# Folding the per-query decay term into the key-term matmul, with contraction rows filled by DMA each step

A Trainium2 kernel in raw Bass, reviewed for correctness before it was run.

## The reference

~~~python
import numpy as np
import jax
import jax.numpy as jnp
def _softmax(x, axis=-1):
    return jax.nn.softmax(x, axis=axis)
def _gelu(x):
    return jax.nn.gelu(x, approximate=True)
def _silu(x):
    return jax.nn.silu(x)
def _sigmoid(x):
    return jax.nn.sigmoid(x)
def _layernorm(x, axis=-1, eps=1e-05):
    m = jnp.mean(x, axis=axis, keepdims=True)
    v = jnp.var(x, axis=axis, keepdims=True)
    return (x - m) / jnp.sqrt(v + eps)
def _scatter_add(tgt, idx, src, axis=0):
    return tgt.at[idx].add(src)
def _segment_sum(src, seg, n):
    return jax.ops.segment_sum(src, seg, n)
kernel_name = 'mk_decoder_preln_d1_seqx_r4_d82642'
def setup_inputs(seed: int=0):
    np.random.seed(seed)
    _w = jnp.asarray
    def _rec_inputs():
        import jax
        import jax.numpy as jnp
        _rk = jax.random.key(seed)
        x = -0.0005207 + 1.001 * jax.random.normal(jax.random.fold_in(_rk, 1), (128, 128, 256), jnp.float32)
        _lenS = 128 - jax.random.randint(jax.random.fold_in(_rk, 7), (128,), 0, max(1, 128 // 4) + 1, jnp.int32)
        _lenS2 = 128 - jax.random.randint(jax.random.fold_in(_rk, 8), (128,), 0, max(1, 128 // 4) + 1, jnp.int32)
        _ctx_1024P = jax.random.normal(jax.random.fold_in(_rk, 11), (128, 16, 256), jnp.float32)
        _ctx_1024c = jax.random.dirichlet(jax.random.fold_in(_rk, 511), 0.3 * jnp.ones((16,), jnp.float32), (128, 128))
        _ctx_1024t = jnp.einsum('bsk,bkd->bsd', _ctx_1024c, _ctx_1024P)
        _ctx_1024t = _ctx_1024t * jax.lax.rsqrt(jnp.mean(jnp.square(_ctx_1024t)) + 1e-12) * 0.953939
        ctx_1024 = -0.000514642 + 1.00011 * (_ctx_1024t + 0.3 * jax.random.normal(jax.random.fold_in(_rk, 611), (128, 128, 256), jnp.float32))
        return (x, ctx_1024)
    x, ctx_1024 = _rec_inputs()
    def _L0_attn_setup():
        import jax, jax.numpy as jnp
        import numpy as np
        SPS_AMPLIFY = 1.5
        SPS_DAMPEN = 0.3
        SPS_DEEP_QUESTION = 0.1
        SPS_EXCLAIM = 0.85
        SPS_QUESTION = 0.25
        SPS_SUPER_EXCLAIM = 0.95
        B, S, D = (4, 512, 256)
        NUM_HEADS = 16
        HEAD_DIM = D // NUM_HEADS
        SCALE = HEAD_DIM ** (-0.5)
        def sps_pro(x):
            xn = jax.nn.sigmoid(x)
            mult = jnp.where(xn > SPS_SUPER_EXCLAIM, 2.0, jnp.where(xn > SPS_EXCLAIM, SPS_AMPLIFY, jnp.where(xn < SPS_DEEP_QUESTION, 0.1, jnp.where(xn < SPS_QUESTION, SPS_DAMPEN, 1.0))))
            return x * mult
        key = jax.random.key(seed)
        k0, k1, k2, k3, k4 = jax.random.split(key, 5)
        s = 1.0 / np.sqrt(D)
        return {'x': jax.random.normal(k0, (B, S, D), dtype=jnp.float32), 'W_qkv': jax.random.uniform(k1, (D, 3 * D), dtype=jnp.float32, minval=-s, maxval=s), 'b_qkv': jax.random.uniform(k2, (3 * D,), dtype=jnp.float32, minval=-s, maxval=s), 'W_proj': jax.random.uniform(k3, (D, D), dtype=jnp.float32, minval=-s, maxval=s), 'b_proj': jax.random.uniform(k4, (D,), dtype=jnp.float32, minval=-s, maxval=s)}
    _L0_attn_all = _L0_attn_setup()
    _L0_attn_in = {k: v for k, v in _L0_attn_all.items() if k in ('W_qkv', 'b_qkv', 'W_proj', 'b_proj')}
    del _L0_attn_all
    def _L0_xattn_setup():
        import jax, jax.numpy as jnp
        import numpy as np
        DIM = 256
        HEADS = 8
        HEAD_DIM = DIM // HEADS
        TAU = HEAD_DIM ** 0.5
        BS, SEQ = (1, 512)
        key = jax.random.key(seed)
        kq, kk, kv, kb = jax.random.split(key, 4)
        q = jax.random.normal(kq, (BS, SEQ, DIM), jnp.float32)
        k = jax.random.normal(kk, (BS, SEQ, DIM), jnp.float32)
        v = jax.random.normal(kv, (BS, SEQ, DIM), jnp.float32)
        Wi_w = jnp.zeros((HEADS, 3 * DIM), jnp.float32)
        Wi_b = 0.1 * jax.random.normal(kb, (HEADS,), jnp.float32)
        Wf_w = jnp.zeros((HEADS, 3 * DIM), jnp.float32)
        Wf_b = jnp.linspace(3.0, 6.0, HEADS, dtype=jnp.float32)
        gn_w = jnp.ones((DIM,), jnp.float32)
        gn_b = jnp.zeros((DIM,), jnp.float32)
        return {'q': q, 'k': k, 'v': v, 'Wi_w': Wi_w, 'Wi_b': Wi_b, 'Wf_w': Wf_w, 'Wf_b': Wf_b, 'gn_w': gn_w, 'gn_b': gn_b}
    _L0_xattn_all = _L0_xattn_setup()
    _L0_xattn_in = {k: v for k, v in _L0_xattn_all.items() if k in ('Wi_w', 'Wi_b', 'Wf_w', 'Wf_b', 'gn_w', 'gn_b')}
    del _L0_xattn_all
    def _L0_ffn_setup():
        import jax, jax.numpy as jnp
        import numpy as np
        LORA_DIM = 16
        LORA_TOKEN_INDEX = 1
        B, S, D, H = (4, 512, 256, 1024)
        key = jax.random.key(seed)
        ks = jax.random.split(key, 6)
        x = jax.random.normal(ks[0], (B, S, D), dtype=jnp.float32)
        W1 = jax.random.normal(ks[1], (H, D), dtype=jnp.float32) * 0.02
        b1 = jnp.zeros((H,), dtype=jnp.float32)
        W2 = jax.random.normal(ks[2], (D, H), dtype=jnp.float32) * 0.02
        b2 = jnp.zeros((D,), dtype=jnp.float32)
        scale = jnp.asarray(0.001, dtype=jnp.float32)
        return {'x': x, 'W1': W1, 'b1': b1, 'W2': W2, 'b2': b2, 'scale': scale}
    _L0_ffn_all = _L0_ffn_setup()
    _L0_ffn_in = {k: v for k, v in _L0_ffn_all.items() if k in ('W1', 'b1', 'W2', 'b2', 'scale')}
    del _L0_ffn_all
    return {'x': x, 'ctx_1024': ctx_1024, 'L0_attn_W_qkv': _L0_attn_in['W_qkv'], 'L0_attn_b_qkv': _L0_attn_in['b_qkv'], 'L0_attn_W_proj': _L0_attn_in['W_proj'], 'L0_attn_b_proj': _L0_attn_in['b_proj'], 'L0_xattn_Wi_w': _L0_xattn_in['Wi_w'], 'L0_xattn_Wi_b': _L0_xattn_in['Wi_b'], 'L0_xattn_Wf_w': _L0_xattn_in['Wf_w'], 'L0_xattn_Wf_b': _L0_xattn_in['Wf_b'], 'L0_xattn_gn_w': _L0_xattn_in['gn_w'], 'L0_xattn_gn_b': _L0_xattn_in['gn_b'], 'L0_ffn_W1': _L0_ffn_in['W1'], 'L0_ffn_b1': _L0_ffn_in['b1'], 'L0_ffn_W2': _L0_ffn_in['W2'], 'L0_ffn_b2': _L0_ffn_in['b2'], 'L0_ffn_scale': _L0_ffn_in['scale']}
def reference(x, ctx_1024, L0_attn_W_qkv, L0_attn_b_qkv, L0_attn_W_proj, L0_attn_b_proj, L0_xattn_Wi_w, L0_xattn_Wi_b, L0_xattn_Wf_w, L0_xattn_Wf_b, L0_xattn_gn_w, L0_xattn_gn_b, L0_ffn_W1, L0_ffn_b1, L0_ffn_W2, L0_ffn_b2, L0_ffn_scale):
    import jax
    import jax.numpy as jnp
    def _L0_attn_ref(x, W_qkv, b_qkv, W_proj, b_proj):
        import jax, jax.numpy as jnp
        import numpy as np
        SPS_AMPLIFY = 1.5
        SPS_DAMPEN = 0.3
        SPS_DEEP_QUESTION = 0.1
        SPS_EXCLAIM = 0.85
        SPS_QUESTION = 0.25
        SPS_SUPER_EXCLAIM = 0.95
        B, S, D = (4, 512, 256)
        NUM_HEADS = 16
        HEAD_DIM = D // NUM_HEADS
        SCALE = HEAD_DIM ** (-0.5)
        def sps_pro(x):
            xn = jax.nn.sigmoid(x)
            mult = jnp.where(xn > SPS_SUPER_EXCLAIM, 2.0, jnp.where(xn > SPS_EXCLAIM, SPS_AMPLIFY, jnp.where(xn < SPS_DEEP_QUESTION, 0.1, jnp.where(xn < SPS_QUESTION, SPS_DAMPEN, 1.0))))
            return x * mult
        qkv = jnp.einsum('bsd,de->bse', x, W_qkv) + b_qkv
        q, k, v = jnp.split(qkv, 3, axis=-1)
        attn = jnp.einsum('bsd,btd->bst', q, k) * SCALE
        attn = sps_pro(attn)
        attn = jax.nn.softmax(attn, axis=-1)
        out = jnp.einsum('bst,btd->bsd', attn, v)
        out = jnp.einsum('bsd,de->bse', out, W_proj) + b_proj
        return out
    def _L0_xattn_ref(q, k, v, Wi_w, Wi_b, Wf_w, Wf_b, gn_w, gn_b):
        import jax, jax.numpy as jnp
        import numpy as np
        DIM = 256
        HEADS = 8
        HEAD_DIM = DIM // HEADS
        TAU = HEAD_DIM ** 0.5
        BS, SEQ = (1, 512)
        bs, seq, dim = q.shape
        gate_in = jnp.concatenate([q, k, v], axis=-1)
        itilde = jnp.einsum('bsd,hd->bhs', gate_in, Wi_w) + Wi_b[None, :, None]
        ftilde = jnp.einsum('bsd,hd->bhs', gate_in, Wf_w) + Wf_b[None, :, None]
        csum = jnp.cumsum(jax.nn.log_sigmoid(ftilde), axis=-1)
        Fmat = csum[..., :, None] - csum[..., None, :]
        mask = jnp.tril(jnp.ones((seq, seq), dtype=bool))
        F_act = jnp.where(mask, Fmat, -jnp.inf)
        Dtilde = F_act + itilde[..., None, :]
        max_d = jnp.max(Dtilde, axis=-1, keepdims=True)
        D = jnp.exp(Dtilde - max_d)
        qh = q.reshape(bs, seq, HEADS, HEAD_DIM).transpose(0, 2, 1, 3)
        kh = k.reshape(bs, seq, HEADS, HEAD_DIM).transpose(0, 2, 1, 3)
        vh = v.reshape(bs, seq, HEADS, HEAD_DIM).transpose(0, 2, 1, 3)
        Ctilde = jnp.einsum('bhid,bhjd->bhij', qh, kh) * D / TAU
        maxit = jnp.maximum(jnp.abs(jnp.sum(Ctilde, axis=-1, keepdims=True)), jnp.exp(-max_d))
        Htilde = jnp.einsum('bhij,bhjd->bhid', Ctilde, vh) / (maxit + 1e-06)
        x = Htilde.transpose(0, 2, 1, 3).reshape(bs * seq, HEADS, HEAD_DIM)
        mean = jnp.mean(x, axis=-1, keepdims=True)
        var = jnp.var(x, axis=-1, keepdims=True)
        xn = (x - mean) / jnp.sqrt(var + 1e-05)
        out = xn.reshape(bs * seq, DIM) * gn_w + gn_b
        return out.reshape(bs, seq, DIM)
    def _L0_ffn_ref(x, W1, b1, W2, b2, scale):
        import jax, jax.numpy as jnp
        import numpy as np
        LORA_DIM = 16
        LORA_TOKEN_INDEX = 1
        B, S, D, H = (4, 512, 256, 1024)
        Bx, Sx, Dx = x.shape
        Hx = W1.shape[0]
        lt = jax.lax.dynamic_slice_in_dim(x, LORA_TOKEN_INDEX, LORA_DIM, axis=1)
        even = lt[:, ::2, :]
        odd = lt[:, 1::2, :]
        m1 = (even[:, :4, :, None] * odd[:, :4, None, :]).reshape(Bx, Hx, Dx)
        m2 = (even[:, 4:, :, None] * odd[:, 4:, None, :]).reshape(Bx, Dx, Hx)
        h = jnp.einsum('bsd,hd->bsh', x, W1) + scale * jnp.einsum('bsd,bhd->bsh', x, m1) + b1
        h = jax.nn.gelu(h, approximate=False)
        out = jnp.einsum('bsh,oh->bso', h, W2) + scale * jnp.einsum('bsh,boh->bso', h, m2) + b2
        return out
    x = x + _L0_attn_ref(_layernorm(x, axis=-1), L0_attn_W_qkv, L0_attn_b_qkv, L0_attn_W_proj, L0_attn_b_proj)
    x = x + _L0_xattn_ref(_layernorm(x, axis=-1), ctx_1024, ctx_1024, L0_xattn_Wi_w, L0_xattn_Wi_b, L0_xattn_Wf_w, L0_xattn_Wf_b, L0_xattn_gn_w, L0_xattn_gn_b)
    x = x + _L0_ffn_ref(_layernorm(x, axis=-1), L0_ffn_W1, L0_ffn_b1, L0_ffn_W2, L0_ffn_b2, L0_ffn_scale)
    return x
_drawn_inputs = setup_inputs
def setup_inputs(seed=0):
    import zlib
    import numpy as np
    out = dict(_drawn_inputs(seed))
    spreads = {'L0_xattn_Wi_w': (0.0, 0.1),
     'L0_xattn_Wf_w': (0.0, 0.1),
     'L0_xattn_gn_w': (1.0, 0.2),
     'L0_xattn_gn_b': (0.0, 0.1),
     'L0_ffn_b1': (0.0, 0.365),
     'L0_ffn_b2': (0.0, 0.1)}
    factors = {'L0_xattn_Wi_b': 64.0}
    for name, (base, spread) in spreads.items():
        noise = np.random.default_rng([zlib.crc32(name.encode()), seed]).standard_normal(out[name].shape)
        drawn = base * np.exp(spread * noise) if base else spread * noise
        out[name] = jnp.asarray(drawn.astype(out[name].dtype))
    for name, factor in factors.items():
        out[name] = (out[name] * factor).astype(out[name].dtype)
    return out
~~~

## The kernel before

This version passed the check below.

Parts that the change does not touch are left out, as marked.

~~~python
from contextlib import ExitStack
import math
import numpy as np
import concourse.bass as bass
from concourse import mybir
F32 = mybir.dt.float32
BF16 = mybir.dt.bfloat16
F32R = mybir.dt.float32r
ACT = mybir.ActivationFunctionType
ALU = mybir.AluOpType
AX_X = mybir.AxisListType.X
P = 128
D = 256
S = 128
G = 4
N = G * S
KD = D // P
HID = 1024
KH = HID // P
HEADS = 8
HD = D // HEADS
R = 4
CB = 4
U = D // CB
EPS = 1e-5
SCALE = (D // 16) ** -0.5
TAU = math.sqrt(HD)
LN_TAU = math.log(TAU)
BIAS_ROW = R
ORDER = (0, 2, 4, 6, 1, 3, 5, 7)
CLAMP = 1e12
BANDS = (-math.log(9.0), -math.log(3.0), math.log(17.0 / 3.0), math.log(19.0))
EXP_SET = "natural_log_exp_and_others"
# ... lines 34 to 53 left out
def build(nc, x, ctx_in, W_qkv, b_qkv, W_proj, b_proj, Wi_w, Wi_b, Wf_w, Wf_b, gn_w, gn_b,
          W1, b1, W2, b2, scale, out):
    NG = x.shape[0] // G
    STEPS = NG + 2
    LAST = STEPS - 1
    ctx = ExitStack()
    with ctx:
        def sb(name, shape, dt=F32):
            return ctx.enter_context(nc.sbuf_tensor(name, shape, dt))
        def sem(name):
            return ctx.enter_context(nc.semaphore(name))
# ... lines 65 to 90 left out
        bias_row = sb("bias_row", [P, 1])
        pick = sb("pick", [96, 32], BF16)
        ident_h = sb("ident_h", [P, P], BF16)
        later = sb("later", [P, P], BF16)
        onehot = sb("onehot", [P, HEADS, 32])
        sel_i = sb("sel_i", [P, 32])
        sel_f = sb("sel_f", [P, 32])
# ... lines 98 to 102 left out
        xn1T = sb("xn1T", [P, KD, N])
        qT = sb("qT", [P, KD, N])
        rowterm = sb("rowterm", [P, G])
        sc = sb("sc", [P, N])
        band_a = sb("band_a", [P, N])
        band_b = sb("band_b", [P, N])
        y = sb("y", [P, N])
        nmx = sb("nmx", [P, G])
        psums = sb("psums", [P, G])
        rinv = sb("rinv", [P, G])
        PT = sb("PT", [P, N])
        pxT = sb("pxT", [P, KD, N])
        x2 = sb("x2", [P, G, D])
        xn2 = sb("xn2", [P, G, D])
        xn2T = sb("xn2T", [P, KD, N])
        QKs = sb("QKs", [P, G, HEADS, P])
        ctxn = sb("ctxn", [P, G, D])
        ctxT = sb("ctxT", [P, KD, N])
        hmean = sb("hmean", [P, G * HEADS])
        vc = sb("vc", [P, G, D])
        xg = sb("xg", [P, G, D])
        gate = sb("gate", [P, P])
        gabs = sb("gabs", [P, P])
        lsig = sb("lsig", [P, P])
        csum = sb("csum", [P, P])
        acs = sb("acs", [32, 2 * P])
        am = sb("am", [32, 2, P])
        amr = sb("amr", [32, 2, P])
        am2 = sb("am2", [32, 2, P], BF16)
        parts = sb("parts", [96, 2, P], BF16)
        em = sb("em", [P, P])
        emT = sb("emT", [P, 32])
        dx = [qT[:, i, :] for i in range(2)]
        C = sb("C", [P, 2, HEADS, P])
        HS = sb("HS", [P, 2, 3 * P])
        HT = sb("HT", [P, 2, 3 * P])
        sq = sb("sq", [P, D])
        v32 = sb("v32", [P, G * HEADS])
        cden = sb("cden", [P, G * HEADS])
        harg = sb("harg", [P, G * HEADS])
        hrs0 = sb("hrs0", [P, G * HEADS])
        htmp = sb("htmp", [P, G * HEADS])
        hrs = sb("hrs", [P, G * HEADS])
        Ng = sb("Ng", [P, G, D])
        x3 = xg
        xn3 = sb("xn3", [P, G, D])
        xn3T = sb("xn3T", [P, KD, N])
        xn3h = sb("xn3h", [P, KD, N], F32R)
        xn3l = sb("xn3l", [P, KD, N], F32R)
        Z = sb("Z", [P, KD, R, 32])
        Zo = sb("Zo", [P, KD, 32])
        E = sb("E", [P, P])
        T = sb("T", [P, 2, N])
        Ev = sb("Ev", [P, D])
        gT = sb("gT", [P, N])
        hs_all = sb("hs_all", [P, KH, N])
        ot = sb("ot", [P, G, D])
        stat = [sb(f"stat{i}", [P, G, 6]) for i in range(3)]
        mean = [sb(f"mean{i}", [P, G]) for i in range(3)]
# ... lines 162 to 167 left out
        def bank(name):
            return ctx.enter_context(nc.psum_tensor(name, [P, 512], F32))
        TAB = [bank("TA"), bank("TB")]
        UAB = [bank("UA"), bank("UB")]
        DD = bank("DD")
        QQ = bank("QQ")
        PV = bank("PV")
        GT = bank("GT")
        UP = UAB + [PV, TAB[1]]
        QKB = [TAB[0], QQ, GT, DD]
        DB = [DD, QQ]
        PB = [PV, UAB[1]]
        OB = [UAB[0], UAB[0], UAB[1], UAB[0]]
        w1n = [xn3T[:, :, :].rearrange("p a b -> p (a b)").rearrange("p (q d) -> p q d", q=4), vc[:, :, :]]
        w2n = [t[:, :, :].rearrange("p a b -> p (a b)") for t in (ctxT, qT)]
        stage = QKs[:, :, :, :].rearrange("p a b c -> p (a b c)")
        wn = stage[:, 0:1536].rearrange("p (k e) -> p k e", k=KD)
        wT = stage[:, 1536:3072].rearrange("p (w k d) -> p w k d", w=3, k=KD)
        wp = stage[:, 3072:3584].rearrange("p (k o) -> p k o", k=KD)
        bB = stage[:, 3584:4096].rearrange("p (w k n) -> p w k n", w=2, k=KD)
        bcol = sb("bcol", [P, 6])
        wgn = xn1T[:, 0, :].rearrange("p n -> p n")
        wg3 = xn2T[:, :, :].rearrange("p a b -> p (a b)")[0:16, 0:3 * D]
        bp_b = sc[:, 0:D]
        w1p = [t[:, 2 * j:2 * j + 2, :].rearrange("p a b -> p (a b)") for t in (Ng, ot) for j in range(2)]
        w2p = [C[:, 0, 4 * j:4 * j + 4, :].rearrange("p a b -> p (a b)") for j in range(2)] + [pxT[:, j, :] for j in range(2)]
        s_load_a = sem("attention_weights_loaded")
        s_load = sem("other_weights_loaded")
        s_gbias = sem("gate_biases_loaded")
        s_ident = sem("ident_made")
        s_zero = sem("zeroed")
        s_idz = sem("ident_step")
        s_set_pe = sem("setup_pe")
        s_set_v = sem("setup_dve")
        s_pre_a = sem("first_log")
        x_loaded = per_step("x_loaded", 16, 16)
        ctx_loaded = per_step("ctx_loaded", 16, 16)
        e_loaded = per_step("e_loaded", 16, 16)
        ev_loaded = per_step("ev_loaded", R * G * 16)
        stored = per_step("stored", 16)
        xn1T_mm = per_step("xn1T_mm", 2, 2)
        ctxT_mm = per_step("ctxT_mm", 2, 2)
        xn2T_mm = per_step("xn2T_mm", 2)
        qT_mm = per_step("qT_mm", 2, 2)
        gate_mm = per_step("gate_mm", 1)
        xn3T_mm = per_step("xn3T_mm", 2)
        score_mm = per_step("score_mm", 1)
        gram_mm = per_step("gram_mm", 1)
        up_mm = per_step("up_mm", KH)
        sel_mm = per_step("sel_mm", 1)
        PT_mm = per_step("PT_mm", 1)
        px_mm = per_step("px_mm", 2)
        wv_mm = per_step("wv_mm", 2)
        em_mm = per_step("em_mm", 1)
        d_mm = per_step("d_mm", 2 * G)
        qk_mm = per_step("qk_mm", 2)
        pv_mm = per_step("pv_mm", G)
        ht_mm = per_step("ht_mm", G)
        down_mm = per_step("down_mm", G)
        gT_mm = per_step("gT_mm", 1)
        adapt_mm = per_step("adapt_mm", G)
        xn1T_ok = per_step("xn1T_ok", 2, 2)
        ctxT_ok = per_step("ctxT_ok", 2, 2)
        xn2T_ok = per_step("xn2T_ok", 2)
        qT_ok = per_step("qT_ok", 2, 2)
        xn3T_ok = per_step("xn3T_ok", 2)
        xn3h_ok = per_step("xn3h_ok", 2)
        sc_ok = per_step("sc_ok", 1)
        QKs_ok = per_step("QKs_ok", 8)
        h_ok = per_step("h_ok", KH)
# ... lines 238 to 260 left out
        acs_ok = per_step("acs_ok", 1)
        parts_ok = per_step("parts_ok", 1)
        md_ok = per_step("md_ok", 1)
        emT_ok = per_step("emT_ok", 1)
# ... lines 265 to 279 left out
        o_g = out.rearrange("(g b) s d -> g s b d", b=G)
        row = lambda a: a.rearrange("(o n) -> o n", o=1).broadcast_to([P, a.shape[0]])
        block = ctx.enter_context(nc.Block())
        @block.sync
        def _(sp):
            def load(dst, src, signal=s_load):
                sp.dma_start(dst, src, allow_slow_non_contiguous=True).then_inc(signal, 16)
            sp.dma_start(xin[:, :, :], x_g[0]).then_inc(x_loaded.h, 16)
            load(wn, W_qkv.rearrange("(k p) e -> p k e", p=P), s_load_a)
            load(wp, W_proj.rearrange("(k p) o -> p k o", p=P), s_load_a)
# ... lines 290 to 299 left out
            load(gnw_b[:, :], row(gn_w))
            load(gnb_b[:, :], row(gn_b))
            load(sc_b[:, :], row(scale))
            sp.dma_start(ctxn[:, :, :], c_g[0]).then_inc(ctx_loaded.h, 16)
            sp.wait_ge(s_zero, 1)
            for b in range(G):
                for t, w in enumerate((Wi_b, Wf_b)):
                    load(gbias[32 * b + 8 * t:32 * b + 8 * t + 8, 0:1], w.rearrange("(n o) -> n o", o=1), s_gbias)
            load(Ev[BIAS_ROW:BIAS_ROW + 1, :], b2.rearrange("(o n) -> o n", o=1), s_gbias)
            def e_rows(it):
                sp.wait_ge(up_mm.h, up_mm.at(it, KH))
                sp.wait_ge(xn_ok[2].h, xn_ok[2].at(it, 1))
                sp.dma_start(E[0::4, :], xn3[1:2 * R:2, :, :].rearrange("r b (j c) -> r (b j) c", j=2))\
                  .then_inc(e_loaded.h, 16)
            e_rows(-1)
            def ev_rows(it):
                sp.wait_ge(adapt_mm.h, adapt_mm.at(it, 0))
                for r in range(R):
                    for b in range(G):
                        sp.dma_start(Ev[8 * b + r::32, r * U:(r + 1) * U],
                                     xn3[9 + 2 * r:10 + 2 * r, b, :].rearrange("o (c u) -> o c u", c=CB))\
                          .then_inc(ev_loaded.h, 16)
            def step(it, nxt, cur, f):
                ev_rows(it)
                sp.wait_ge(xb_ok.h, xb_ok.at(it, 1))
                sp.dma_start(xin[:, :, :], x_g[nxt]).then_inc(x_loaded.h, 16)
                sp.wait_ge(ctxT_mm.h, ctxT_mm.at(it, 0))
                sp.wait_ge(vc_ok.h, vc_ok.at(it, 1))
                sp.dma_start(ctxn[:, :, :], c_g[cur]).then_inc(ctx_loaded.h, 16)
                e_rows(it)
                sp.wait_ge(ot_ok.h, ot_ok.at(it, G))
                sp.dma_start(o_g[f], ot[:, :, :]).then_inc(stored.h, 16)
            for it in range(2):
                step(it, min(it + 1, NG - 1), it, 0)
            with sp.Fori(2, NG - 1) as it:
                step(it, it + 1, it, it - 2)
            for it in range(NG - 1, LAST):
                step(it, NG - 1, min(it, NG - 1), it - 2)
            ev_rows(LAST)
            sp.wait_ge(ot_ok.h, ot_ok.at(LAST, G))
            sp.dma_start(o_g[NG - 1], ot[:, :, :]).then_inc(stored.h, 16)
            sp.wait_ge(x_loaded.h, x_loaded.at(LAST, 0))
            sp.wait_ge(e_loaded.h, e_loaded.at(LAST, 0))
            sp.wait_ge(ctx_loaded.h, ctx_loaded.at(LAST, 0))
            sp.wait_ge(stored.h, stored.at(STEPS, 0))
        @block.gpsimd
        def _(pool):
            for c in opened:
                pool.sem_inc(c.h, 1)
            pool.memset(ident[:, :], 0.0).then_inc(s_idz, 1)
            pool.memset(sel_i[:, :], 0.0)
            pool.memset(ident_h[:, :], 0.0)
            pool.memset(later[:, :], 0.0)
            pool.memset(sel_f[:, :], 0.0)
            pool.memset(sel_nf[:, :], 0.0)
            pool.memset(pick[:, :], 0.0)
            pool.memset(onehot[:, :, :], 0.0).then_inc(s_idz, 1)
            pool.wait_ge(s_idz, 2)
            pool.affine_select(out=ident[:, :], in_=ident[:, :], compare_op=ALU.not_equal, fill=1.0,
                               base=0, pattern=[[-1, P]], channel_multiplier=1).then_inc(s_ident, 1)
            for t, base, val in ((sel_i, 0, 1.0), (sel_f, -8, 1.0), (sel_nf, -8, -1.0)):
                v = t[:, :].rearrange("p (b h) -> p b h", b=G)
                pool.affine_select(out=v, in_=v, compare_op=ALU.not_equal, fill=val, base=base,
                                   pattern=[[-32, G], [-1, 8]], channel_multiplier=1)
            pool.affine_select(out=pick[0:32, :], in_=pick[0:32, :], compare_op=ALU.not_equal, fill=1.0,
                               base=0, pattern=[[-1, 32]], channel_multiplier=1)
            pool.affine_select(out=ident_h[:, :], in_=ident_h[:, :], compare_op=ALU.not_equal, fill=1.0,
                               base=0, pattern=[[-1, P]], channel_multiplier=1)
            pool.affine_select(out=later[:, :], in_=later[:, :], compare_op=ALU.is_ge, fill=-1e30,
                               base=0, pattern=[[1, P]], channel_multiplier=-1)
            pool.memset(onehot[:, 0:4, 0:1], 1.0)
# ... lines 371 to 389 left out
            def step(it):
# ... lines 391 to 393 left out
                pool.wait_ge(xn3l_ok.h, xn3l_ok.at(it, 2))
                pool.tensor_tensor(xg[:, :, :], x2[:, :, :], gnb_b[:, :].unsqueeze(1).broadcast_to([P, G, D]),
                                   ALU.add).then_inc(xg_ok.h, 1)
                pool.wait_ge(x_loaded.h, x_loaded.at(it, 0))
                pool.wait_ge(xn_ok[1].h, xn_ok[1].at(it, 0))
                pool.wait_ge(xg_ok.h, xg_ok.at(it, 1))
                pool.tensor_tensor(x2[:, :, :], xin[:, :, :], cvp[:, :].unsqueeze(1).broadcast_to([P, G, D]),
                                   ALU.add).then_inc(xb_ok.h, 1)
                pool.wait_ge(hmean_ok.h, hmean_ok.at(it, 0))
                pool.wait_ge(pv_mm.h, pv_mm.at(it, 0))
                pool.tensor_tensor(vc[:, :, :].rearrange("p b (h d) -> p (b h) d", h=HEADS),
                                   ctxn[:, :, :].rearrange("p b (h d) -> p (b h) d", h=HEADS),
                                   hmean[:, :].unsqueeze(2).broadcast_to([P, G * HEADS, HD]),
                                   ALU.subtract).then_inc(vc_ok.h, 1)
                for b in range(G):
# ... lines 409 to 413 left out
        def _(act):
# ... lines 415 to 434 left out
            def evac_xn2T(it):
                for c in range(KD):
                    act.wait_ge(xn2T_mm.h, xn2T_mm.at(it, c + 1))
                    if c == 0:
                        act.wait_ge(gate_mm.h, gate_mm.at(it, 0))
                        act.wait_ge(qk_mm.h, qk_mm.at(it, 0))
                    act.activation(xn2T[:, c, :], DB[1 - c][:, :], ACT.Copy).then_inc(xn2T_ok.h, 1)
            def evac_ctxT(it):
                evac(it, ctxT_mm, ctxT_ok, [QQ, DD], ctxT, [qk_mm])
# ... lines 444 to 451 left out
            evac_qT(-1, 1)
            def step(it, last=False):
                a.start(it)
                for c in range(KD):
# ... lines 456 to 494 left out
                act.preload_act_table_set(EXP_SET)
                def dexp(b, hf):
                    act.wait_ge(d_mm.h, d_mm.at(it, 2 * b + hf + 1))
                    act.wait_ge(c_ok.h, c_ok.at(it, max(2 * b + hf - 1, 0)))
                    act.activation(dx[hf], DB[hf][:, :], ACT.Exp)\
                        .then_inc(dexp_ok.h, 1)
                def hs(b):
# ... lines 502 to 558 left out
            with act.Fori(0, LAST) as it:
                step(it)
            step(LAST, last=True)
        @block.vector
        def _(dve):
            v = v_chain
            setup = [0]
            def done(ins):
                setup[0] += 1
                ins.then_inc(s_set_v, 1)
# ... lines 569 to 597 left out
            dve.wait_ge(x_loaded.h, 16)
            ln_stats(0, xin, done)
            dve.wait_ge(rs0_ok[0].h, 1)
            ln_scale(0, done)
            ln_apply(0, xin, xn1)
            dve.wait_ge(s_load_a, 16 * LOADS_A)
            done(dve.tensor_copy(bB, bcol[:, 2:6].rearrange("p (w k) -> p w k", w=2).unsqueeze(3)
                                 .broadcast_to([P, 2, KD, P])))
            done(dve.tensor_tensor(wgn[0:16, 0:D], wg3[:, D:2 * D], wg3[:, 2 * D:3 * D], ALU.add))
            n = 0
            for w in range(3):
                n += 1
                dve.wait_ge(s_set_pe, n)
                done(dve.tensor_copy(wT[:, w, :, :].rearrange("p k d -> p (k d)"), TAB[w % 2][:, :]))
            for k in range(KD):
                n += 1
                dve.wait_ge(s_set_pe, n)
                done(dve.tensor_copy(A_w[:, k, :], UAB[k][:, 0:D]))
            for k in range(KD):
                n += 1
                dve.wait_ge(s_set_pe, n)
                done(dve.tensor_copy(Wvp[:, k, :], UAB[k][:, 0:D]))
            n += 1
            dve.wait_ge(s_set_pe, n)
            done(dve.tensor_scalar(wrow[:, :], DD[:, 0:D], SCALE, None, ALU.mult))
            done(dve.tensor_tensor(cvp[:, :], DD[:, D:2 * D], bp_b, ALU.add))
            done(dve.tensor_copy(cq[:, :], QQ[:, 0:KD]))
            done(dve.tensor_scalar(c0[:, :], QQ[:, KD:KD + 1], SCALE, None, ALU.mult))
            dve.wait_ge(s_load, 16 * LOADS)
            for i in range(4):
                done(dve.tensor_copy(
                    w1p[i].rearrange("p (q c u) -> p q c u", q=4, c=2),
                    w1n[i % 2].rearrange("p q (u c) -> p q c u", c=CB)[:, :, 2 * (i // 2):2 * (i // 2) + 2, :]))
            for i in range(4):
                for o in range(KD):
                    done(dve.tensor_copy(w2p[i][:, o * D:(o + 1) * D].rearrange("p (c u) -> p c u", c=CB),
                                         w2n[o][:, i * D:(i + 1) * D].rearrange("p (u c) -> p c u", c=CB)))
            n += 1
            dve.wait_ge(s_set_pe, n)
            dve.wait_ge(s_zero, 1)
            done(dve.tensor_reduce(own_t[:, :], sel_t[:, :, :], AX_X, ALU.add))
            done(dve.tensor_reduce(own_g[:, :], sel_g[:, :, :], AX_X, ALU.add))
            done(dve.tensor_scalar(own_g[:, :], own_g[:, :], sc_b[:, 0:1], bias_row[:, 0:1], ALU.mult, ALU.add))
            dve.wait_ge(s_gbias, 16 * (2 * G + 1))
            done(dve.tensor_copy(WgT[:, :, 0:16], PV[:, 0:64].rearrange("p (k n) -> p k n", k=4)))
            done(dve.tensor_copy(pick[32:64, :], pick[0:32, :]))
            done(dve.tensor_copy(pick[64:96, :], pick[0:32, :]))
            for i in range(4):
                n += 1
                dve.wait_ge(s_set_pe, n)
                half = slice((i % 2) * 512, (i % 2) * 512 + 512)
                src = TAB[i % 2][:, :].rearrange("p (r u c) -> p r u c", r=2, c=CB)
                hi, lo = (w[:, i // 2, half].rearrange("p (r c u) -> p r u c", r=2, c=CB) for w in (W1h, W1l))
                done(dve.tensor_copy(hi, src))
                done(dve.tensor_tensor(lo, src, hi.bitcast(F32), ALU.subtract))
            for i in range(4):
                n += 1
                dve.wait_ge(s_set_pe, n)
                src = TAB[i % 2][:, :].rearrange("p (k o) -> p k o", k=2)
                done(dve.tensor_copy(W2f[:, 2 * i:2 * i + 2, :], src))
            def value_means(it, link):
                dve.wait_ge(ctx_loaded.h, ctx_loaded.at(it, 16))
                dve.wait_ge(vc_ok.h, vc_ok.at(it, 1))
                link(dve.tensor_reduce(hmean[:, :], ctxn[:, :, :].rearrange("p b (h d) -> p (b h) d", h=HEADS),
                                       AX_X, ALU.add))
                dve.tensor_scalar(hmean[:, :], hmean[:, :], 1.0 / HD, None, ALU.mult).then_inc(hmean_ok.h, 1)
            def row_terms(it, link):
                for b in range(G):
                    product = (sc, band_a)[b // 2][:, (b % 2) * D:(b % 2) * D + D]
                    ins = dve.tensor_tensor_reduce(product, xn1[:, b, :], wrow[:, :], 1.0, 0.0, ALU.mult, ALU.add,
                                                   rowterm[:, b:b + 1])
                link(ins)
                dve.tensor_scalar(rowterm[:, :], rowterm[:, :], c0[:, 0:1], None, ALU.add).then_inc(rowterm_ok.h, 1)
            value_means(-1, done)
            assert setup[0] == SETUP_V, setup[0]
            def step(it, last=False):
                v.start(it)
                link = lambda ins: v.link(dve, ins)
                dve.wait_ge(xn3T_ok.h, xn3T_ok.at(it, 2))
                tokens = xn3T[:, :, :].rearrange("p k (b s) -> p k b s", b=G)
                for k in range(KD):
                    ins = dve.tensor_scalar(Z[:, k, :, 0:32:4].rearrange("p r (b j) -> p r b j", j=2),
                                            tokens[:, k, :, 2:2 + 2 * R:2].rearrange("p b r -> p r b")
                                            .unsqueeze(3).broadcast_to([P, R, G, 2]),
                                            sc_b[:, 0:1], None, ALU.mult)
                ins.then_inc(z_ok.h, 1)
# ... lines 684 to 694 left out
                for j in range(2):
                    dve.tensor_tensor(T[:, j, :].rearrange("p (b s) -> p b s", b=G),
                                      GT[:, :].rearrange("p (b s) -> p b s", b=G),
                                      own_t[:, G * j:G * j + G].unsqueeze(2).broadcast_to([P, G, S]),
                                      ALU.mult).then_inc(t_ok.h, 1)
                if not last:
# ... lines 701 to 707 left out
                if not last:
# ... lines 709 to 735 left out
                    dve.wait_ge(v.h, v.upto(neg))
                    hi = v.mark(dve.tensor_copy(parts[0:32, :, :], am[:, :, :]))
                    dve.wait_ge(v.h, v.upto(scores))
                    top = v.mark(dve.tensor_reduce(nmx[:, :], y[:, :].rearrange("p (b t) -> p b t", b=G), AX_X, ALU.max))
                    dve.wait_ge(v.h, v.upto(hi))
                    rest = v.mark(dve.tensor_tensor(amr[:, :, :], am[:, :, :], parts[0:32, :, :], ALU.subtract))
                    dve.wait_ge(v.h, v.upto(top))
                    dve.tensor_scalar(nmx[:, :], nmx[:, :], -1.0, None, ALU.mult).then_inc(y_ok.h, 1)
                    dve.wait_ge(v.h, v.upto(rest))
                    link(dve.tensor_copy(am2[:, :, :], amr[:, :, :]))
                    dve.tensor_copy(parts[32:64, :, :], am2[:, :, :])
                    dve.tensor_tensor(parts[64:96, :, :], amr[:, :, :], am2[:, :, :], ALU.subtract)\
                       .then_inc(parts_ok.h, 1)
                def o_out(b):
                    dve.wait_ge(adapt_mm.h, adapt_mm.at(it, b + 1))
# ... lines 751 to 753 left out
                def gT_copy():
                    dve.wait_ge(gT_mm.h, gT_mm.at(it, 1))
                    dve.wait_ge(adapt_mm.h, adapt_mm.at(it, 0))
                    dve.scalar_tensor_tensor(gT[:, :].rearrange("p (b s) -> p b s", b=G),
                                             GT[:, :].rearrange("p (b s) -> p b s", b=G), bias_row[:, 0:1],
                                             own_g[:, :].unsqueeze(2).broadcast_to([P, G, S]),
                                             ALU.add, ALU.mult).then_inc(gT_ok.h, 1)
                if last:
# ... lines 762 to 764 left out
                    return
                def weigh_qk(b, hf):
                    k = 2 * b + hf
                    dve.wait_ge(dexp_ok.h, dexp_ok.at(it, k + 1))
                    dve.wait_ge(QKs_ok.h, QKs_ok.at(it, 4 * (b // 2) + 4))
                    dve.wait_ge(pv_mm.h, pv_mm.at(it, max(b - 1, 0)))
                    dve.tensor_tensor(C[:, b % 2, 4 * hf:4 * hf + 4, :].rearrange("p h i -> p (h i)"), dx[hf],
                                      QKs[:, b, 4 * hf:4 * hf + 4, :].rearrange("p h i -> p (h i)"), ALU.mult)\
                        .then_inc(c_ok.h, 1)
                def head_sums(b):
# ... lines 775 to 781 left out
                    dve.wait_ge(sq_ok.h, sq_ok.at(it, b + 1))
                    dve.tensor_reduce(v32[:, 8 * b:8 * b + 8], sq[:, :].rearrange("p (h d) -> p h d", h=HEADS),
                                      AX_X, ALU.add).then_inc(hred_ok.h, 1)
                def add_x2(b):
# ... lines 786 to 832 left out
                dve.wait_ge(ng_ok.h, ng_ok.at(it, G))
                heads = Ng[:, :, :].rearrange("p b (h d) -> p (b h) d", h=HEADS)
                normed = v.mark(dve.tensor_tensor(heads, heads, hrs[:, :].unsqueeze(2).broadcast_to(
                    [P, G * HEADS, HD]), ALU.mult))
                dve.wait_ge(xg_ok.h, xg_ok.at(it, 1))
                dve.wait_ge(v.h, v.upto(normed))
# ... lines 839 to 860 left out
            with dve.Fori(0, LAST) as it:
                step(it)
            step(LAST, last=True)
        @block.tensor
        def _(pe):
# ... lines 866 to 921 left out
            for i in range(4):
                pe.wait_ge(s_set_v, V_W1 if i < 2 else V_TAB + 2 * (i - 1))
                for q in range(4):
                    src = w1p[i][:, q * P:(q + 1) * P]
                    ins = pe.transpose(TAB[i % 2][:, q * P:(q + 1) * P], src, ident[:, :])
                ins.then_inc(s_set_pe, 1)
            for i in range(4):
                pe.wait_ge(s_set_v, V_TAB + 6 + 2 * i if i < 2 else V_TAB + 7 + i)
                for kk in range(2):
                    for oc in range(KD):
# ... lines 932 to 940 left out
            def step(it, last=False):
# ... lines 942 to 970 left out
                def up(i):
# ... lines 972 to 979 left out
                    for w, xt in ((W1h, xn3h), (W1l, xn3h), (W1h, xn3l)):
                        for k in range(KD):
                            if i == 0 and xt is xn3l:
                                pe.wait_ge(xn3l_ok.h, xn3l_ok.at(it, k + 1))
                            pe.matmul(UP[i % 4][:, :], w[:, k, hc * P:(hc + 1) * P], xt[:, k, :],
                                      start=(w is W1h and xt is xn3h and k == 0), stop=False)
                def up_adapter(j):
                    pe.wait_ge(t_ok.h, t_ok.at(it, j + 1))
                    if j == 0:
                        pe.wait_ge(e_loaded.h, e_loaded.at(it, 0))
                    for r in range(R):
                        pe.matmul(UP[r][:, :], E[32 * r:32 * r + 32, :], T[32 * r:32 * r + 32, j, :],
                                  start=False, stop=True).then_inc(up_mm.h, 1)
                def qk(t):
                    if t == 0:
# ... lines 995 to 1001 left out
                    for b in range(2):
                        tok = slice((2 * t + b) * S, (2 * t + b + 1) * S)
                        for f in range(2):
                            for r in range(4):
                                lane = slice(32 * r, 32 * r + 32)
                                ins = pe.matmul(QKB[r][:, (2 * b + f) * P:(2 * b + f + 1) * P],
                                                ctxT[lane, f, tok], xn2T[lane, f, tok], start=True, stop=True)
                    ins.then_inc(qk_mm.h, 1)
                for i in range(4):
# ... lines 1011 to 1016 left out
                if not last:
                    pe.wait_ge(csum_ok.h, csum_ok.at(it, 1))
                    pe.matmul(DD[0:32, 0:P], sel_i[:, :], gate[:, :], start=True, stop=False)
                    pe.matmul(DD[0:32, 0:P], sel_nf[:, :], csum[:, :], start=False, stop=True)
                    pe.matmul(DD[0:32, P:2 * P], sel_f[:, :], csum[:, :], start=True, stop=True).then_inc(sel_mm.h, 1)
                for i in range(4, KH):
                    up(i)
# ... lines 1024 to 1038 left out
                    ins.then_inc(down_mm.h, 1)
                def low_rank():
                    pe.wait_ge(zo_ok.h, zo_ok.at(it, 1))
                    if not last:
                        pe.wait_ge(emT_ok.h, emT_ok.at(it, 1))
                    pe.wait_ge(h_ok.h, h_ok.at(it, KH))
                    for k in range(KD):
                        for c in range(CB):
                            ins = pe.matmul(GT[32 * c:32 * c + 32, :], Zo[:, k, :], hs_all[:, KD * c + k, :],
                                            start=(k == 0), stop=(k == 1))
                    ins.then_inc(gT_mm.h, 1)
                def adapt(b):
                    if b == 0:
                        pe.wait_ge(gT_ok.h, gT_ok.at(it, 1))
                        pe.wait_ge(ev_loaded.h, ev_loaded.at(it, R * G * 16))
                    pe.matmul(OB[b][:, 0:D], gT[:, b * S:(b + 1) * S], Ev[:, :], start=False, stop=True,
                              skip_group_check=True).then_inc(adapt_mm.h, 1)
                if last:
                    low_rank()
                    for b in range(G):
                        down(b)
                        adapt(b)
                    return
                def decay(b, hf):
                    k = 2 * b + hf
                    pe.wait_ge(dexp_ok.h, dexp_ok.at(it, max(k - 1, 0)))
                    if k == 0:
                        pe.wait_ge(QKs_ok.h, QKs_ok.at(it, 8))
                        pe.wait_ge(parts_ok.h, parts_ok.at(it, 1))
                    h0 = HEADS * b + 4 * hf
                    pe.matmul(DB[hf][:, :], parts[:, 0, :], pick[:, h0:h0 + 4].unsqueeze(2).broadcast_to([96, 4, P]),
                              start=True, stop=True)
                    pe.matmul(DB[hf][:, :], ident_h[:, :], later[:, :].unsqueeze(1).broadcast_to([P, 4, P]),
                              start=False, stop=True, skip_group_check=True)
                    for h in range(4):
                        ins = pe.matmul(DB[hf][:, h * P:(h + 1) * P], pick[:, h0 + h:h0 + h + 1].broadcast_to([96, P]), parts[:, 1, :],
                                        start=False, stop=True, skip_group_check=True)
                    ins.then_inc(d_mm.h, 1)
                def pv(b):
                    pe.wait_ge(HT_ok.h, HT_ok.at(it, max(b - 1, 0)))
                    pe.wait_ge(c_ok.h, c_ok.at(it, 2 * b + 2))
                    if b == 0:
                        pe.wait_ge(vc_ok.h, vc_ok.at(it, 1))
                    elif b == 1:
                        pe.wait_ge(h_ok.h, h_ok.at(it, 6))
                    bank = PB[b % 2]
                    for h in range(HEADS):
                        q = 32 * (h % 4)
                        pe.matmul(bank[q:q + 32, 2 * P:3 * P], onehot[:, h, :], C[:, b % 2, h, :],
                                  start=(h < 4), stop=(h >= 4))
                    for h in range(HEADS):
                        q = 32 * (h % 4)
                        ins = pe.matmul(bank[q:q + 32, (h // 4) * P:(h // 4 + 1) * P], vc[:, b, HD * h:HD * h + HD],
                                        C[:, b % 2, h, :], start=True, stop=True)
                    ins.then_inc(pv_mm.h, 1)
                def turn_h(b):
                    pe.wait_ge(HS_ok.h, HS_ok.at(it, b + 1))
                    for k in range(3):
                        ins = pe.transpose(PB[b % 2][:, k * P:(k + 1) * P], HS[:, b % 2, k * P:(k + 1) * P], ident[:, :])
                    ins.then_inc(ht_mm.h, 1)
                def turn_em():
                    pe.wait_ge(em_ok.h, em_ok.at(it, 1))
                    pe.wait_ge(QKs_ok.h, QKs_ok.at(it, 8))
                    pe.transpose(GT[:, 0:P], em[:, :], ident[:, :]).then_inc(em_mm.h, 1)
                def turn_probs():
                    pe.wait_ge(probs_ok.h, probs_ok.at(it, 1))
# ... lines 1105 to 1107 left out
                def mix(m):
                    pe.wait_ge(PT_ok.h, PT_ok.at(it, 1))
                    for b in range(G):
                        ins = pe.matmul(TAB[m][:, b * S:(b + 1) * S], xn1[:, b, m * P:(m + 1) * P],
                                        PT[:, b * S:(b + 1) * S], start=True, stop=True)
                    ins.then_inc(px_mm.h, 1)
                def values(b):
# ... lines 1115 to 1138 left out
                pv(2)
                decay(3, 1)
                values(0)
                turn_h(2)
                values(1)
                pv(3)
                values(2)
                values(3)
                turn_h(3)
                down(1)
                adapt(1)
                turn_xn1(it)
                turn_ctx(it)
                down(2)
                adapt(2)
                project_q(it, 0, 0)
                project_q(it, 0, 1)
                project_q(it, 1, 0)
                project_q(it, 1, 1)
                down(3)
                adapt(3)
            with pe.Fori(0, LAST) as it:
                step(it)
            step(LAST, last=True)
LOADS_A = 6
LOADS = 2 * KD + CB + 3
V_WT = 7 + 2 + 1
V_BIAS = V_WT + 2 + 2 + 2 + 4
V_W1 = V_BIAS + 4
V_TAB = V_W1 + 8 + 1 + 2 + 3
SETUP_V = V_TAB + 8 + 4 + 1
def kernel(**inputs):
    import concourse.bacc as bacc
    from concourse.bass_utils import run_bass_kernel_spmd
    nc = bacc.Bacc("TRN2", target_bir_lowering=False, num_devices=1)
    names = ["x", "ctx_1024", "L0_attn_W_qkv", "L0_attn_b_qkv", "L0_attn_W_proj", "L0_attn_b_proj",
             "L0_xattn_Wi_w", "L0_xattn_Wi_b", "L0_xattn_Wf_w", "L0_xattn_Wf_b", "L0_xattn_gn_w",
             "L0_xattn_gn_b", "L0_ffn_W1", "L0_ffn_b1", "L0_ffn_W2", "L0_ffn_b2", "L0_ffn_scale"]
    arrays, args = {}, []
    for name in names:
        a = np.ascontiguousarray(inputs[name])
        if a.ndim == 0:
            a = a.reshape(1)
        arrays[name] = a
        args.append(nc.dram_tensor(name, a.shape, mybir.dt.from_np(a.dtype), kind="ExternalInput").ap())
    out = nc.dram_tensor("out", arrays["x"].shape, F32, kind="ExternalOutput").ap()
    build(nc, *args, out)
    r = run_bass_kernel_spmd(nc, [arrays], core_ids=[0])
    return r.results[0]["out"]
~~~

## The change

The decay exponent for each batch and half was built by six matmuls: one for the key term, one for the causal mask, and four that broadcast the query term head by head. This version widens the contraction from 96 to 99 rows. Three rows of ones in `parts` meet three rows of a new `moving` tile, which hold the query term's three bf16 pieces for all 32 batch-head pairs, so one matmul yields both terms and the mask matmul closes the group. The first 96 rows of `moving` are the expanded `pick`, made once in setup. The last three are refilled each step by three SBUF-to-SBUF DMAs from the sync queue.

~~~diff
--- before.py
+++ after.py
@@ -128,9 +128,10 @@
         acs = sb("acs", [32, 2 * P])
         am = sb("am", [32, 2, P])
         amr = sb("amr", [32, 2, P])
         am2 = sb("am2", [32, 2, P], BF16)
-        parts = sb("parts", [96, 2, P], BF16)
+        parts = sb("parts", [99, 2, P], BF16)
+        moving = sb("moving", [99, G * HEADS, P], BF16)
         em = sb("em", [P, P])
         emT = sb("emT", [P, 32])
         dx = [qT[:, i, :] for i in range(2)]
         C = sb("C", [P, 2, HEADS, P])
@@ -204,8 +205,9 @@
         ctx_loaded = per_step("ctx_loaded", 16, 16)
         e_loaded = per_step("e_loaded", 16, 16)
         ev_loaded = per_step("ev_loaded", R * G * 16)
         stored = per_step("stored", 16)
+        moving_loaded = per_step("moving_loaded", 3 * 16)
         xn1T_mm = per_step("xn1T_mm", 2, 2)
         ctxT_mm = per_step("ctxT_mm", 2, 2)
         xn2T_mm = per_step("xn2T_mm", 2)
         qT_mm = per_step("qT_mm", 2, 2)
@@ -325,8 +327,12 @@
                 sp.dma_start(xin[:, :, :], x_g[nxt]).then_inc(x_loaded.h, 16)
                 sp.wait_ge(ctxT_mm.h, ctxT_mm.at(it, 0))
                 sp.wait_ge(vc_ok.h, vc_ok.at(it, 1))
                 sp.dma_start(ctxn[:, :, :], c_g[cur]).then_inc(ctx_loaded.h, 16)
+                sp.wait_ge(parts_ok.h, parts_ok.at(it, 1))
+                for i in range(3):
+                    sp.dma_start(moving[96 + i:97 + i, :, :], parts[32 * i:32 * i + 32, 1, :])\
+                      .then_inc(moving_loaded.h, 16)
                 e_rows(it)
                 sp.wait_ge(ot_ok.h, ot_ok.at(it, G))
                 sp.dma_start(o_g[f], ot[:, :, :]).then_inc(stored.h, 16)
             for it in range(2):
@@ -641,8 +647,10 @@
             dve.wait_ge(s_gbias, 16 * (2 * G + 1))
             done(dve.tensor_copy(WgT[:, :, 0:16], PV[:, 0:64].rearrange("p (k n) -> p k n", k=4)))
             done(dve.tensor_copy(pick[32:64, :], pick[0:32, :]))
             done(dve.tensor_copy(pick[64:96, :], pick[0:32, :]))
+            done(dve.memset(parts[96:99, 0, :], 1.0))
+            done(dve.tensor_copy(moving[0:96, :, :], pick[:, :].unsqueeze(2).broadcast_to([96, G * HEADS, P])))
             for i in range(4):
                 n += 1
                 dve.wait_ge(s_set_pe, n)
                 half = slice((i % 2) * 512, (i % 2) * 512 + 512)
@@ -1064,16 +1072,14 @@
                     pe.wait_ge(dexp_ok.h, dexp_ok.at(it, max(k - 1, 0)))
                     if k == 0:
                         pe.wait_ge(QKs_ok.h, QKs_ok.at(it, 8))
                         pe.wait_ge(parts_ok.h, parts_ok.at(it, 1))
+                        pe.wait_ge(moving_loaded.h, moving_loaded.at(it, 3 * 16))
                     h0 = HEADS * b + 4 * hf
-                    pe.matmul(DB[hf][:, :], parts[:, 0, :], pick[:, h0:h0 + 4].unsqueeze(2).broadcast_to([96, 4, P]),
+                    pe.matmul(DB[hf][:, :], parts[:, 0, :], moving[:, h0:h0 + 4, :],
                               start=True, stop=True)
-                    pe.matmul(DB[hf][:, :], ident_h[:, :], later[:, :].unsqueeze(1).broadcast_to([P, 4, P]),
-                              start=False, stop=True, skip_group_check=True)
-                    for h in range(4):
-                        ins = pe.matmul(DB[hf][:, h * P:(h + 1) * P], pick[:, h0 + h:h0 + h + 1].broadcast_to([96, P]), parts[:, 1, :],
-                                        start=False, stop=True, skip_group_check=True)
+                    ins = pe.matmul(DB[hf][:, :], ident_h[:, :], later[:, :].unsqueeze(1).broadcast_to([P, 4, P]),
+                                    start=False, stop=True, skip_group_check=True)
                     ins.then_inc(d_mm.h, 1)
                 def pv(b):
                     pe.wait_ge(HT_ok.h, HT_ok.at(it, max(b - 1, 0)))
                     pe.wait_ge(c_ok.h, c_ok.at(it, 2 * b + 2))
@@ -1164,9 +1170,9 @@
 LOADS = 2 * KD + CB + 3
 V_WT = 7 + 2 + 1
 V_BIAS = V_WT + 2 + 2 + 2 + 4
 V_W1 = V_BIAS + 4
-V_TAB = V_W1 + 8 + 1 + 2 + 3
+V_TAB = V_W1 + 8 + 1 + 2 + 5
 SETUP_V = V_TAB + 8 + 4 + 1
 def kernel(**inputs):
     import concourse.bacc as bacc
     from concourse.bass_utils import run_bass_kernel_spmd
~~~

## The check

The check is the build for the chip, then a run in the instruction-level simulator with its race detector on. The run must end, and the outputs must be finite and agree with the reference within bounds. The ways it can end:

A. it passes
B. a data race: two accesses to the same memory (SBUF, PSUM or DRAM) that nothing orders, a PSUM bank conflict among them
C. a semaphore race: a wait that different increments can meet, or an increment or clear that is not ordered with a wait and can change what the wait sees
D. deadlock or hang: instructions wait on each other for ever, whether the build finds the cycle, the simulator stops, or the run times out
E. NaN or inf turns up in an output or on the way
F. wrong values: finite, but they differ from the reference by more than the check allows
G. a read of memory that was never written or still holds another tile's data, or an access out of bounds
H. the build refuses the kernel: no space, an operand or instruction that the hardware rules do not allow, or a check of the builder such as low-precision accumulation
I. the chip stops the program with an error

## The review, before the run

**Algebra and layout.** `pick[r, c]` is one where r mod 32 equals c. Rows 0–95 therefore still give hi+mid+lo of `am[h, 0, j]`. The DMA puts `parts[32*i + h, 1, :]` into `moving[96+i, h, :]`. With ones in `parts[96:99, 0, :]`, each output (j, h, i) gains the three pieces of `am[h, 1, i]`, as the four removed matmuls did. Products with 1.0 are exact and the sum is fp32. The mask is now added last, and -1e30 swamps any term in either order.

**PSUM.** The first matmul has `start=True` and covers all 512 columns. The mask accumulates onto them. `d_mm` still rises once per `decay`, eight per step. The `dexp_ok` wait that frees the bank is unchanged.

**Shapes.** The DMA destination is [1, 32, 128] and the source [32, 128], both bf16 with 256-byte runs. The existing `Ev` DMA pairs [4, 64] with [1, 4, 64], so unequal ranks are already accepted. K=99 from partition 0 and a memset of three partitions from 96 are legal.

**Uninitialised reads.** `parts[96:99, 1, :]` is never written, but PE reads only index 0 and the DMA reads rows 0–95. Every `moving` row read is written.

**`pick` to `moving` in setup.** The copy reads rows that DVE wrote two instructions earlier. `done` shows only its increment, and its following lines are left out. The old code already uses `done` between dependent instructions: `own_g` is reduced then rescaled, `hi` is written then subtracted, and `value_means(-1, done)` uses it where a chain link is required. That version passed, so the same separation covers this copy.

**Setup counts.** Two new `done` calls precede the W1 copies, and `V_TAB` grows by two (3 to 5). PE's `V_TAB + 2 * (i - 1)` and `V_TAB + 6 + 2 * i`, and the `SETUP_V` assertion, move with it.

**`moving` reused across steps.** The next step's DMA follows `ev_rows`, which waits `adapt_mm.at(it, 0)`. This means all four `adapt` matmuls of the previous step are done. `adapt(3)` follows `decay(3, 1)` in PE order, and matmuls complete in order, so the old rows are no longer being read.

**`parts` overwritten while the DMA reads.** PE waits `moving_loaded.at(it, 3 * 16)` before its first decay matmul. `d_mm`, `dexp_ok` and `weigh_qk` carry that order back to DVE before its next-step write. In the forward direction, SP waits `parts_ok`, raised by the last of DVE's in-order writes.

**Semaphore.** Three DMAs add 16 each, and the only wait is for the full 48. The next step's three cannot start until PE has passed this wait. SP issues them in all steps 0 to LAST-1, exactly the steps in which PE runs `decay`. The total is 33 × 48 = 1584.

**Deadlock.** This deserves the least trust, since `parts_ok` now stands in SP's stream. Before it, SP needs only the previous step's `adapt_mm` and `ctxT_mm`, plus this step's `xb_ok` and `vc_ok`. Pool raises `xb_ok` after `xn3l_ok`, which PE's `up(0)` already needs before decay. It raises `vc_ok` after the previous step's `hmean_ok` and `pv_mm`. The x and ctx loads are issued before the new wait. What lies behind it is `e_rows(it)`, used by the next step's `up_adapter`, and the output store. No cycle closes.

**Space.** `moving` costs 32 × 128 × 2 = 8 KiB per partition. The visible tiles plus plausible hidden weights come to about 181 KiB, so the total is near 189 KiB. The Trainium skill's SBUF page gives about 208 KiB usable on trn2. The hidden allocations leave some doubt.

A 86%, B 4%, C 1%, D 3%, E 1%, F 1%, G 1%, H 3%, I 0%

Forecast: A

## The result

The version passed the check. It also gave the right result on a Trainium2 chip.

## An earlier try

An earlier version of this change failed with a data race:

~~~text
RaceCondition: Serialization hazard (Pool instruction with Q7 core 6 writing SBUF partitions 96-111 then Pool instruction with Q7 core 0 writing SBUF partitions 96-111): the earlier instruction is Pool instruction #20 and engine Pool is only synchronized with Pool instructions through #12 when the current instruction issues; two Q7 cores both reading, or both writing, the same 16 SBUF partitions at the same time can corrupt data and hang the Pool engine (seen on trn2 hardware). Make the Pool engine wait for the earlier instruction's completion before it issues the current one.
Earlier instruction:
I-397 :  PL TensorScalarAffineSelect out=[dt.bfloat16@later_set:[[128, 128], [1, 128]]] in=[R[Pool_val_-246811958_398], dt.bfloat16@later_set:[[128, 128], [1, 128]]] base=0 pattern=[[1, 128]] channel_multiplier=-1 compare_op=AluOpType.is_ge fill_value=nan 
Current instruction:
I-400 :  PL Memset out=[dt.bfloat16@parts_set+24576:[[256, 3], [1, 128]]] mode=Const constant=16256 
~~~

From that version to this one:

~~~diff
--- before.py
+++ after.py
@@ -367,19 +367,18 @@
                 v = t[:, :].rearrange("p (b h) -> p b h", b=G)
                 pool.affine_select(out=v, in_=v, compare_op=ALU.not_equal, fill=val, base=base,
                                    pattern=[[-32, G], [-1, 8]], channel_multiplier=1)
             pool.affine_select(out=pick[0:32, :], in_=pick[0:32, :], compare_op=ALU.not_equal, fill=1.0,
                                base=0, pattern=[[-1, 32]], channel_multiplier=1)
             pool.affine_select(out=ident_h[:, :], in_=ident_h[:, :], compare_op=ALU.not_equal, fill=1.0,
                                base=0, pattern=[[-1, P]], channel_multiplier=1)
             pool.affine_select(out=later[:, :], in_=later[:, :], compare_op=ALU.is_ge, fill=-1e30,
                                base=0, pattern=[[1, P]], channel_multiplier=-1)
-            pool.memset(parts[96:99, 0, :], 1.0)
             pool.memset(onehot[:, 0:4, 0:1], 1.0)
             pool.memset(onehot[:, 4:8, 1:2], 1.0)
             pool.memset(ones[:, :], 1.0)
             pool.memset(lntau[:, :], LN_TAU)
             pool.memset(bias_row[:, :], 0.0)
             pool.memset(sel_t[:, :, :], 0.0)
             pool.memset(sel_g[:, :, :], 0.0).then_inc(s_idz, 1)
             pool.wait_ge(s_idz, 3)
             pool.affine_select(out=bias_row[:, :], in_=bias_row[:, :], compare_op=ALU.not_equal, fill=1.0,
@@ -643,18 +642,19 @@
             dve.wait_ge(s_set_pe, n)
             dve.wait_ge(s_zero, 1)
             done(dve.tensor_reduce(own_t[:, :], sel_t[:, :, :], AX_X, ALU.add))
             done(dve.tensor_reduce(own_g[:, :], sel_g[:, :, :], AX_X, ALU.add))
             done(dve.tensor_scalar(own_g[:, :], own_g[:, :], sc_b[:, 0:1], bias_row[:, 0:1], ALU.mult, ALU.add))
             dve.wait_ge(s_gbias, 16 * (2 * G + 1))
             done(dve.tensor_copy(WgT[:, :, 0:16], PV[:, 0:64].rearrange("p (k n) -> p k n", k=4)))
             done(dve.tensor_copy(pick[32:64, :], pick[0:32, :]))
             done(dve.tensor_copy(pick[64:96, :], pick[0:32, :]))
+            done(dve.memset(parts[96:99, 0, :], 1.0))
             done(dve.tensor_copy(moving[0:96, :, :], pick[:, :].unsqueeze(2).broadcast_to([96, G * HEADS, P])))
             for i in range(4):
                 n += 1
                 dve.wait_ge(s_set_pe, n)
                 half = slice((i % 2) * 512, (i % 2) * 512 + 512)
                 src = TAB[i % 2][:, :].rearrange("p (r u c) -> p r u c", r=2, c=CB)
                 hi, lo = (w[:, i // 2, half].rearrange("p (r c u) -> p r u c", r=2, c=CB) for w in (W1h, W1l))
                 done(dve.tensor_copy(hi, src))
                 done(dve.tensor_tensor(lo, src, hi.bitcast(F32), ALU.subtract))
@@ -1165,19 +1165,19 @@
                 adapt(3)
             with pe.Fori(0, LAST) as it:
                 step(it)
             step(LAST, last=True)
 LOADS_A = 6
 LOADS = 2 * KD + CB + 3
 V_WT = 7 + 2 + 1
 V_BIAS = V_WT + 2 + 2 + 2 + 4
 V_W1 = V_BIAS + 4
-V_TAB = V_W1 + 8 + 1 + 2 + 4
+V_TAB = V_W1 + 8 + 1 + 2 + 5
 SETUP_V = V_TAB + 8 + 4 + 1
 def kernel(**inputs):
     import concourse.bacc as bacc
     from concourse.bass_utils import run_bass_kernel_spmd
     nc = bacc.Bacc("TRN2", target_bir_lowering=False, num_devices=1)
     names = ["x", "ctx_1024", "L0_attn_W_qkv", "L0_attn_b_qkv", "L0_attn_W_proj", "L0_attn_b_proj",
              "L0_xattn_Wi_w", "L0_xattn_Wi_b", "L0_xattn_Wf_w", "L0_xattn_Wf_b", "L0_xattn_gn_w",
              "L0_xattn_gn_b", "L0_ffn_W1", "L0_ffn_b1", "L0_ffn_W2", "L0_ffn_b2", "L0_ffn_scale"]
     arrays, args = {}, []
~~~

## Which parts matter

Each of these was run through the same check:

- the change without its part at lines 329 to 329 (from `e_rows(it)`) of the kernel before: deadlocked ("DeadlockException: Deadlock detected! / simulate(): machine quiescent with 14 timeline(s) still parked — deadlock: /   core 0 I-1040: parked on SemWait { wait: SyncWait { sync_type: semaphore, id: 150, ant_name: Some("dexp_ok"), wait_mode: sem_ge_reg, wait_value: None, wait_reg: Some("DVE_tmp_1036") }, receive_overhead_ns: 11 }")
- the change without its part at lines 645 to 645 (from `for i in range(4):`) of the kernel before: was refused by the build ("AssertionError: 51 /   line 1189, in kernel: build(nc, *args, out) /   line 568, in build: @block.vector")
- the change without its part at lines 1068 to 1075 (from `h0 = HEADS * b + 4 * hf`) of the kernel before: was refused by the build ("AssertionError: matmul contraction dimension (K) mismatch: lhsT has 99, rhs has 96 /   line 872, in build: @block.tensor /   line 1169, in _: step(it)")

## Why

**Algebra.** Rows 0–95 of `moving` are `pick` expanded over 128 columns, so they select the three key pieces as before. Rows 96–98 hold the three query pieces. They meet the ones from `done(dve.memset(parts[96:99, 0, :], 1.0))`, so one K=99 matmul gives both terms. The in-step DVE writes to `parts` stop at row 95, so the ones survive every trip. With the `decay` edit left out, the build stops on "lhsT has 99, rhs has 96", so the wider tile and the new operand need each other.

**Setup rows.** Counting the `done` calls, the memset is increment 39 of `s_set_v` and the `moving` copy is increment 40. PE's last such wait in the printed lines, `V_TAB + 7 + i` at i=3, is 50, and it precedes PE's step loop. Without the two DVE lines the build reports 51 against `SETUP_V` = 53. The counter check therefore guards the pairing of those lines with `V_TAB`.

**The ones row and its engine.** The earlier try put the same memset on Pool, after the `later` affine select. The two write different tensors, but both touch partitions 96–111. The tool names core 6 for the first and core 0 for the second, with Pool synchronised only through #12. The Trainium skill's GPSIMD page says that consecutive Pool instructions are no barrier between cores. Moving the memset to DVE removed the pair, and the `done` call there raised the constant from 4 to 5.

**Query rows each step.** SP waits `parts_ok.at(it, 1)`, sends three DMAs, and PE waits `moving_loaded.at(it, 3 * 16)` before its first decay matmul. The Trainium skill's DMA page says only the full count shows that data has landed. Here the only in-step wait is for the whole 48. A wait for 16 or 32 could have let PE read early (not run).

With the SP wait and the three DMAs left out together, the run deadlocks. In code order, PE stands at `moving_loaded` in `decay(0, 0)`, with no increment to come. ACT's `dexp` then lacks `d_mm`, and DVE's `weigh_qk` waits on `dexp_ok`, the wait that the tool prints. That run does not test the `parts_ok` wait alone. Without it, the DMAs could read `parts` while DVE writes it (not run).

**Place in SP's stream.** The new lines stand before the output store. That store waits `ot_ok.at(it, G)`. `o_out(b)` waits `adapt_mm.at(it, b + 1)`, and PE issues `adapt(3)` after `decay(3, 1)`. Placed behind that wait, the DMAs would close a cycle: PE waiting for SP's DMAs, SP waiting for PE's last adapter (not run).

**Reuse.** The next step's DMAs follow `ev_rows(it)`, which waits `adapt_mm.at(it, 0)`. The last read of `moving` precedes `adapt(3)` in PE order. DVE rewrites `parts` only after a step whose decay matmuls PE began after the full 48.

**Not settled.** No run removes the `parts_ok` wait by itself or moves the DMAs. The bodies of `per_step` and part of `done` are left out. The gain in speed is not shown either.

## On a chip

The result states that this version also gave the right result on a Trainium2 chip, so for that run the simulator's verdict held on the chip. How the three small DMAs and the wait before decay affect time on the chip rests on nothing shown.

## The review in hindsight

The forecast was right. The steps that carried it were the count of `done` calls against `V_TAB`, the chain from `moving_loaded` back to DVE, and the walk through SP's waits ahead of `parts_ok`. The left-out runs confirm the count assertion and the dependence of PE on the DMAs.

There are two thin spots, neither of them an error. The memset was passed with "a memset of three partitions from 96 are legal", and nothing was said of which engine runs it. The earlier try shows that the same memset on Pool was a hazard. In the deadlock paragraph, the review listed `e_rows(it)` and the store as lying behind the new wait. It did not say that the order matters, although `ot_ok` depends on adapters issued after decay.

## What to carry to other kernels

When a setup write is added on Pool, compare its partition range with those of the earlier Pool instructions whose completion Pool has not yet waited for, even if the tensors differ: two Q7 cores writing the same 16 partitions was reported as a race. When a DMA fills part of a matmul operand each trip, check that the consumer waits for the sum of all increments and that the buffer's last reader is ordered before the next fill. If setup increments are counted by hand, move every constant that counts past the added one; an assertion on the total catches a wrong total at build time, but not an increment put in the wrong place.
